# A change to a kernel

A Trainium2 kernel in raw Bass. Each change is traced through the code before it is run; then its result is given, and at the end why.

## The inputs

From the reference program:

~~~python
kernel_name = 'mk_flamingo_gated_d2_seqx_r8_5d1c3a'
~~~

The reference program's inputs, by name, type and shape:

~~~text
x: float32 [64, 64, 256]
ctx_2048: float32 [64, 64, 256]
g_xattn: float32 [2]
g_ffn: float32 [2]
L0_xattn_Wq: float32 [256, 256]
L0_xattn_bq: float32 [256]
L0_xattn_Wk: float32 [256, 256]
L0_xattn_bk: float32 [256]
L0_xattn_Wv: float32 [256, 256]
L0_xattn_bv: float32 [256]
L0_xattn_Wo: float32 [256, 256]
L0_xattn_bo: float32 [256]
L0_ffn_gate_w: float32 [16, 256]
L0_ffn_gate_b: float32 [16]
L0_ffn_w1: float32 [16, 176, 256]
L0_ffn_b1: float32 [16, 176]
L0_ffn_w2: float32 [16, 256, 176]
L0_ffn_b2: float32 [16, 256]
L0_ffn_w3: float32 [16, 176, 256]
L0_ffn_b3: float32 [16, 176]
L0_ffn_ws1: float32 [352, 256]
L0_ffn_bs1: float32 [352]
L0_ffn_ws2: float32 [256, 352]
L0_ffn_bs2: float32 [256]
L0_ffn_ws3: float32 [352, 256]
L0_ffn_bs3: float32 [352]
L1_xattn_w: float32 [256]
L1_xattn_u: float32 [256]
L1_ffn_gate_weight: float32 [64, 256]
L1_ffn_gate_up_weights: float32 [64, 256, 192]
L1_ffn_down_weights: float32 [64, 96, 256]
~~~

## The kernel

This version passes the check below. Parts that the changes do not touch are left out, as marked.

~~~python
from contextlib import ExitStack
import concourse.bass as bass
from concourse import mybir
F32 = mybir.dt.float32
BF16 = mybir.dt.bfloat16
I32 = mybir.dt.int32
U32 = mybir.dt.uint32
ALU = mybir.AluOpType
ACT = mybir.ActivationFunctionType
AX = mybir.AxisListType.X
P = 128
D = 256
KC = D // P
NTOK = 64 * 64
NT = NTOK // P
GT = 4
GS = GT * P
NG = NTOK // GS
HEADS = 16
HD = D // HEADS
TB = P // HD
NN = GS // TB
BR = P // HEADS
BC = NN // BR
SEQ = 64
GB = GS // SEQ
EPS = 1e-5
LOW = -1e38
HS = 352
HSP = [128, 128, 96]
CHOICES = 8
TD = 16
YB = 8
HB = 4
NB = TD // HB
WB = 8
CH1 = CHOICES + 1
META = CHOICES + 2 * CH1
RW = D + META
RS = NB
SUM_ROOM = 8
SUM_ROOM0 = 10
YR = {"a": 13, "b": YB}
IX = 32
FAR = 4096
ROUND = 12582912.0
VT = YB
VE = 2 * VT
class Layer:
    def __init__(self, name, experts, top, hidden, chunks, bias):
        self.name, self.E, self.K, self.H, self.NC, self.bias = name, experts, top, hidden, chunks, bias
        self.MH = hidden // chunks
        self.tiles = -(-(NTOK * top // P + experts - 1) // TD) * TD
        self.up0 = 2 * KC * hidden
        self.W = self.up0 + chunks * D
        self.bits = (experts - 1).bit_length()
L0 = Layer("a", 16, 6, 176, 2, True)
L1 = Layer("b", 64, 8, 96, 1, False)
MT = max(L0.tiles, L1.tiles)
UNITS = KC * NG
GROUP_STEPS = 24
STAGGER = 3
MIX0 = 70
KEYS0 = MIX0 - 6
ROWS0 = MIX0 + 19
# ... lines 66 to 71 stand in the diff
    qkv_d = nc.dram_tensor("qkv_d", (NG, 3, D, GS), F32).ap()
    o_d = nc.dram_tensor("o_d", (NG, D, GS), F32).ap()
    x_d = nc.dram_tensor("x_d", (P, NT * D), F32).ap()
    xs_d = {L.name: nc.dram_tensor(f"xs_{L.name}", (L.tiles * P, RW), F32).ap() for L in (L0, L1)}
    void_d = nc.dram_tensor("void_d", (VE * P, RW), F32).ap()
    y_d = {L.name: nc.dram_tensor(f"y_{L.name}", (NTOK * CHOICES + VE * P, D), F32).ap() for L in (L0, L1)}
    ctx = ExitStack()
    with ctx:
        names = {}
        def sb_in(stack):
            def sb(name, shape, dt=F32):
                names[name] = names.get(name, 0) + 1
                return stack.enter_context(nc.sbuf_tensor(f"{name}_{names[name]}", shape, dt))
            return sb
        def sem(name):
            return ctx.enter_context(nc.semaphore(name))
        sb = sb_in(ctx)
        big = NT * D * 4
        x_res = nc.alloc_sbuf_tensor_at("x_res", [P, NT, D], F32, offset=nc.sbuf_top - big)
        q_room = 3 * HEADS * NN * 4
        q_first = nc.alloc_sbuf_tensor_at("q_pad0", [P, 3 * HEADS, NN], F32, offset=nc.sbuf_top - big - q_room)
        ident = sb("ident", [P, P])
        ones = sb("ones", [P, P])
        ones_h = sb("ones_h", [P, P], BF16)
        before = sb("before", [P, P], BF16)
        tgate = sb("tgate", [P, 4])
        stats = sb("stats", [P, NT, 6])
        mean = sb("mean", [P, NT])
        rstd = sb("rstd", [P, NT])
        mean_v = sb("mean_v", [P, NT])
        tmp_t = sb("tmp_t", [P, NT])
        slot_of = sb("slot_of", [P, NT, CHOICES], I32)
        tile_no = sb("tile_no", [P, MT + HB])
        lane = sb("lane", [P, 1])
        tail = sb("tail", [P, NT, CH1 + 1])
        tile_w = sb("tile_w", [1, MT // 4], I32)
        need_w = sb("need_w", [1, MT // HB], I32)
        first_open = sb("first_open", [P, NG])
        place = {L.name: sb(f"place_{L.name}", [1, 4]) for L in (L0, L1)}
        tile_ef = sb("tile_ef", [P, MT])
        h_y = sb("h_y", [P, YB, D])
        e_xT = h_y[:].rearrange("p (s c a) d -> p s c (a d)", s=2, c=KC)
        ps = ctx.enter_context(nc.psum_tensor("ps", [P, 8, 512], F32))
        with ExitStack() as st:
            s_ = sb_in(st)
            k_diag = [s_(f"k_diag{s}", [P, TB, HEADS, NN]) for s in range(2)]
            k_end = nc.sbuf_base
            v_diag = s_("v_diag", [P, TB, HD, NN])
            bo_row = s_("bo_row", [P, D])
            a_base = nc.sbuf_base
            q_pad = [q_first, s_("q_pad1", [P, 3 * HEADS, NN])]
            probs = s_("probs", [P, 2, BC * P])
            pT_pad = s_("pT_pad", [P, NN, 3 * HEADS])
            o_nm = s_("o_nm", [P, BC * P])
            oT = s_("oT", [P, 2, HEADS, NN])
            smax = s_("smax", [P, BC * TB])
            rsum = s_("rsum", [P, 2, BC * TB])
            assert nc.sbuf_base <= nc.sbuf_top - big - q_room
        with ExitStack() as st:
            s_ = sb_in(st)
            s_("diagonals", [P, (a_base - nc.sbuf_base) // 4])
            n_x = s_("n_x", [P, 2, GT, D])
            a_w = s_("a_w", [P, 3 * KC, D])
            a_b = s_("a_b", [P, 3 * KC])
            a_ctx = s_("a_ctx", [P, 2, KC, GS])
            a_xT = s_("a_xT", [P, 2, KC, GS])
            a_kv = s_("a_kv", [P, 2, 2 * KC, GS])
            a_q = s_("a_q", [P, KC, GS])
            assert nc.sbuf_base <= nc.sbuf_top - big - q_room, (nc.sbuf_base, nc.sbuf_top - big - q_room)
        def routing(s_, E, late=None):
            s_late = late or s_
            r = dict(
                p=s_("r_p", [P, GT, E]), hot=s_("r_hot", [P, GT, E]),
                ge=s_("r_ge", [P, GT, E]), s=s_("r_s", [P, GT, E]), m=s_("r_m", [P, GT, E], BF16),
                t1=s_("r_t1", [P, GT]), t2=s_("r_t2", [P, GT]), val=s_("r_val", [P, GT, CHOICES]),
                idx=s_("r_idx", [P, GT, CHOICES], U32), sl=s_("r_sl", [P, GT, CHOICES]), ie=s_("r_ie", [P, E]),
                cnt=[s_(f"r_cnt{i}", [P, E]) for i in range(2)], K=[s_(f"r_K{i}", [P, E]) for i in range(2)],
                end=[s_(f"r_end{i}", [P, E]) for i in range(2)], off=s_("r_off", [P, E]), base=s_("r_base", [P, E]),
                lim=s_("r_lim", [P, E]), up=s_("r_up", [P, E]), new=s_("r_new", [P, E]), d=s_("r_d", [P, E]),
                dg=s_("r_dg", [P, E]), on=s_("r_on", [P, E]), endc=s_("r_endc", [P, NG]),
                acc=s_late("r_acc", [P, MT]), acc_h=s_late("r_acc_h", [P, MT], BF16), fl=s_late("r_fl", [P, MT]),
                word=s_late("r_word", [1, MT // 4]))
            return r
        with ExitStack() as st:
            s_ = sb_in(st)
            s_("h_x", [P, NB, HB, RW])
            r_l = {"a": routing(s_, L0.E)}
            r_by = s_("r_by", [P, GT, L0.E])
            hot4 = s_("hot4", [P, GT, L0.K, L0.E])
            hot4p = s_("hot4p", [P, GT, L0.K, L0.E])
            r_gb = s_("r_gb", [P, L0.E])
            e_g0 = s_("e_g0", [P, KC, L0.E])
            e_w1 = s_("e_w1", [P, KC, HS])
            e_w3 = s_("e_w3", [P, KC, HS])
            e_w2 = s_("e_w2", [P, 3, D])
            e_b = s_("e_b", [P, 6])
            e_bs2 = s_("e_bs2", [P, D])
            e_z = s_("e_z", [P, 2, 2 * D])
            e_sg = s_("e_sg", [P, 2, GS])
            e_h = s_("e_h", [P, 3, GS])
            d_base = nc.sbuf_base
            d_w = s_("d_w", [P, KC, D])
            d_o = s_("d_o", [P, 2, KC, GS])
            g0_end = nc.sbuf_base
# ... lines 176 to 182 stand in the diff
            with ExitStack() as st1:
                s1 = sb_in(st1)
                h_l = {"b": small(s1, L1)}
                h_xT = s1("h_xT", [P, 2, KC, P])
                h_h = s1("h_h", [P, 2, L1.H])
                h_hT = s1("h_hT", [P, 2, L1.NC, P])
                s_b = s1("s_b", [P, CHOICES // 2 * D])
                s_x = s1("s_x", [P, 2, D])
                w1_base = nc.sbuf_top - L1.E * L1.W * 4 - 256
                assert nc.sbuf_base <= w1_base
                s1("gap1", [P, (w1_base - nc.sbuf_base) // 4])
                w_all1 = s1("w_all1", [P, L1.E * L1.W])
            with ExitStack() as st1:
                s1 = sb_in(st1)
                late_base = [None]
                with ExitStack() as st2:
                    s2 = sb_in(st2)
                    s2("r_room", [P, (8896 + 32) // 4])
                    late_base[0] = nc.sbuf_base
                    h_pair = s2("h_pair", [P, 2, 2 * D])
                    h_l["a"] = small(s2, L0)
                    h_h0 = s2("h_h0", [P, 2, L0.NC, L0.MH + 1])
                    h_y2 = s2("h_y2", [P, YR["a"] - YB, D])
                    k_base = nc.sbuf_base
                    h_c = s2("h_c", [P, 2, L0.K * D])
                    if nc.sbuf_base < d_base:
                        s2("gap2", [P, (d_base - nc.sbuf_base) // 4])
                    h_e = s2("h_e", [P, 2, HB, RW])
                    if nc.sbuf_base < g0_end:
                        s2("gap3", [P, (g0_end - nc.sbuf_base) // 4])
                    b_sel = s2("b_sel", [P, L0.E, P], BF16)
                    b_row = s2("b_row", [P, 2 * L0.H], BF16)
                    with ExitStack() as st3:
                        s3 = sb_in(st3)
                        b_f = s3("b_f", [P, 2, 2 * L0.H])
                        b_h = s3("b_h", [P, 2 * L0.H], BF16)
                    unit_base = nc.sbuf_base
                    w_k = [s2(f"w_k{c}", [P, GB, SEQ + 1]) for c in range(KC)]
                    w_o = [s2(f"w_o{c}", [P, GB, SEQ + 1]) for c in range(KC)]
                    w_a = [s2(f"w_a{c}", [P, GB, SEQ + 1]) for c in range(KC)]
                    w_e = [s2(f"w_e{c}", [P, GB, SEQ + 1]) for c in range(KC)]
                    w_q = [s2("w_q0", [P, GB, SEQ + 1])]
                    w0_base = nc.sbuf_top - big - L0.E * L0.W * 4
                    assert nc.sbuf_base <= w0_base, (nc.sbuf_base, w0_base)
                    if nc.sbuf_base < w0_base:
                        s2("gap4", [P, (w0_base - nc.sbuf_base) // 4])
                    w_all0 = s2("w_all0", [P, L0.E * L0.W])
                    assert nc.sbuf_base == nc.sbuf_top - big
                    xg = s2("xg", [P, XG, GT, D])
                    w_n1 = s2("w_n1", [P, GT, D])
                    w_q.append(s2("w_q1", [P, GB, SEQ + 1]))
                    w_dec = s2("w_dec", [P, KC, GB, SEQ + 1])
                    w_v = s2("w_v", [P, KC, GS])
                    w_xT = s2("w_xT", [P, KC, GS])
                    e_g1 = s2("e_g1", [P, KC, L1.E])
                    w_wu = s2("w_wu", [P, 2 * KC])
                    w_half = s2("w_half", [P, 2 * KC])
                    assert nc.sbuf_base <= nc.sbuf_top, (nc.sbuf_base, nc.sbuf_top)
                with ExitStack() as st2:
                    s2 = sb_in(st2)
                    def late(name, shape, dt=F32):
                        t = nc.alloc_sbuf_tensor_at(name, shape, dt, offset=late_base[0])
                        late_base[0] += -(-shape[1] * (2 if dt == BF16 else 4) // 32) * 32
                        return t
                    r0_base = late_base[0]
                    r_l["b"] = routing(s2, L1.E, late)
                    assert nc.sbuf_base <= r0_base, (nc.sbuf_base, r0_base)
# ... lines 250 to 253 left out
        with ExitStack() as st:
            s_ = sb_in(st)
            s_("h_x", [P, NB, HB, RW])
# ... lines 257 to 259 left out
        x_ring = {"a": [h_e[:, m] for m in range(2)] + [h_x[:, m] for m in range(SL1, NB)],
                  "b": [h_x[:, m] for m in range(NB - 1)]}
# ... lines 262 to 268 left out
        assert sum(void_parts) * VT == L1.tiles
# ... lines 270 to 333 left out
        for L in (L0, L1):
            n = L.name
            lay[n] = dict(
                row_st=row_st if L is L0 else row_st1, slots=NB if L is L0 else SL1,
# ... lines 338 to 343 left out
                s_done=sem(f"s_done{n}"),
                h_done=sem(f"h_done{n}"),
                ht_done=sem(f"ht_done{n}"),
                ht_ready=sem(f"ht_ready{n}") if L is L1 else None,
                d_done=sem(f"d_done{n}"),
                y_done=sem(f"y_done{n}"),
                y_st=y_st, y0=0 if L is L0 else 16 * (L0.tiles // YR["a"]),
            )
        sx_in = sem("sx_in")
        s_done = sem("s_done")
# ... lines 354 to 417 left out
        halves = [h_x[:, NB - 1].rearrange("p j c -> p (j c)")[:, 0:CHOICES // 2 * D], s_b[:]]
# ... lines 419 to 425 left out
        def voids_landed(eng, g):
            eng.wait_ge(void0_st[g % 2], 16 * sum(voids_of(i + 1) - voids_of(i) for i in range(2 + g % 2, g + 1, 2)))
        def voids1_landed(eng, g):
            eng.wait_ge(void1_st[g % 2], void10 + 16 * sum(void_parts[g % 2:g + 1:2]))
# ... lines 430 to 433 left out
        def wait_stage(eng, name):
            eng.wait_ge(stage_done, sum(ended_by[s] for s in stages[:stages.index(name) + 1]))
# ... lines 436 to 438 left out
        def result_buffer(L, i):
            first = len(y_first[L.name])
            return y_first[L.name][i] if i < first else y_ring[L.name][(i - first) % YR[L.name]]
# ... lines 442 to 448 left out
        def results_landed(eng, L, tiles=None):
# ... lines 450 to 456 left out
        def _(sp):
# ... lines 458 to 568 left out
            def token_in(t):
                if t % GT == 0:
                    results_landed(sp, L1, tiles_of_groups(L1, t // GT + 1))
                if t:
                    sp.wait_ge(s_done, t)
# ... lines 574 to 583 left out
            def slots(L):
# ... lines 585 to 589 left out
                if L is L1:
# ... lines 591 to 593 left out
                def dispatched_from(m):
                    if L is L0 and m < 2:
                        sp.wait_ge(op_done, NG)
                    elif L is L0:
                        sp.wait_ge(row_st[m], 16 * GT * L0.K * (NG // NB))
# ... lines 599 to 602 left out
                sp.wait_ge(need_ready, 1 if L is L0 else 2)
                for m in range(-(-(MIX_STEPS + 1) // HB) + nb - 1 if L is L0 else max(n, max(load_at) + 1)):
                    if m < n:
                        if m >= nb:
                            sp.wait_ge(q["t_done"], HB * (m - nb + 1) + (0 if L is L0 else 2))
# ... lines 608 to 613 left out
                    if L is L0:
# ... lines 615 to 620 left out
            def default_copy1(i):
                part = next(k for k in range(NG) if i < sum(void_parts[:k + 1]))
# ... lines 623 to 673 left out
            sp.wait_ge(s_done, NT - GT)
# ... lines 675 to 685 left out
        w_count = {"a": L0.E // 4, "b": L0.E // 4 + sum(-(-(e1 - e0) // WB) for e0, e1 in weight_parts)}
        @block.gpsimd
        def _(pool):
# ... lines 689 to 767 left out
            def store(L, i):
                pool.wait_ge(lay[L.name]["y_done"], i + 1 if L is L0 else i + YB + 1)
                pool.sem_inc(spacer, 1)
                pool.indirect_dma_start(
                    y_d[L.name], bass.IndirectOffsetOnAxis(ap=h_l[L.name]["ix"][:, i % IX:i % IX + 1], axis=0),
                    result_buffer(L, i), None).then_inc(result_stored(L, i), 16)
# ... lines 774 to 788 left out
        def _(pe):
# ... lines 790 to 889 left out
            def turned(L, g):
                pe.wait_ge(g_norm, done[L.name] + g + 1)
                for j in range(GT):
                    for c in range(KC):
                        m = pe.transpose(ps[:, turn_bank[L.name] + c, j * P:(j + 1) * P], h_x[:, g % NB, j, c * P:(c + 1) * P],
# ... lines 895 to 970 left out
            def experts(L, w_all):
                q = lay[L.name]
                h1 = L.H // L.NC
# ... lines 974 to 980 left out
                                         rows[:, s % HB, c * P:(c + 1) * P], ident[:])
                    m.then_inc(q["t_done"], 1)
                def up(i, s, e):
                    pe.wait_ge(q["t_ready"], i + 3)
                    for c in range(KC):
                        m = pe.matmul(ps[:, 2 + s % 2, 0:2 * L.H], h_xT[:, s % 2, c, :],
                                      w_all[:, bass.ds(e * L.W + c * 2 * L.H, 2 * L.H)],
                                      start=(c == 0), stop=(c == KC - 1))
                    m.then_inc(q["u_done"], 1)
                def turn(i, s):
                    pe.wait_ge(q["h_done"], i + 3)
                    for j in range(L.NC):
                        m = pe.transpose(ps[0:h1, 4 + s % 2, j * P:(j + 1) * P],
                                         h_h[:, s % 2, j * h1:(j + 1) * h1], ident[:])
                    m.then_inc(q["ht_done"], 1)
                def down(i, s, e):
                    pe.wait_ge(q["ht_ready"], i + 3)
                    pe.wait_ge(q["y_done"], i + YB - 1)
                    for j in range(L.NC):
                        w = h1 + (1 if L.bias and j == 0 else 0)
                        m = pe.matmul(ps[:, 6 + s % 2, 0:D], h_hT[0:w, s % 2, j, :],
                                      w_all[0:w, bass.ds(e * L.W + L.up0 + j * D, D)],
                                      start=(j == 0), stop=(j == L.NC - 1))
                    m.then_inc(q["d_done"], 1)
                last = [None] * 4
                def body(b, first):
                    known = list(last)
                    for s in range(TD):
                        j = TD * b + s
                        tr(j, s, b)
                        if not (first and s < 3):
                            turn(j - 3, (s - 3) % TD)
                        if not (first and s < 1):
                            up(j - 1, (s - 1) % TD, known[s + 3])
                        if s % 4 == 0:
                            known += four_experts(pe, L, TD // 4 * b + s // 4)
                        if not (first and s < 4):
                            down(j - 4, (s - 4) % TD, known[s])
                    last[:] = known[TD:]
                pe.wait_ge(w_in, 16 * w_count[L.name])
                body(0, True)
                for b in range(1, L.tiles // TD):
                    body(b, False)
                n = L.tiles
                known = last
                turn(n - 3, (n - 3) % TD)
                up(n - 1, (n - 1) % TD, known[3])
                down(n - 4, (n - 4) % TD, known[0])
                turn(n - 2, (n - 2) % TD)
                down(n - 3, (n - 3) % TD, known[1])
                turn(n - 1, (n - 1) % TD)
                down(n - 2, (n - 2) % TD, known[2])
                down(n - 1, (n - 1) % TD, known[3])
            def first_experts():
                q = lay["a"]
                h1 = L0.MH
                def tr(j):
                    nb = len(x_ring["a"])
                    if j % HB == 0:
                        pe.wait_ge(q["x_in"][j // HB % nb], 16 * (j // HB // nb) + 16)
                    for c in range(KC):
                        m = pe.transpose(ps[:, j % 2, c * P:(c + 1) * P],
                                         x_ring["a"][j // HB % nb][:, j % HB, c * P:(c + 1) * P], ident[:])
                    m.then_inc(q["t_done"], 1)
                def turn(i):
                    pe.wait_ge(q["h_done"], i + 1)
                    for k in range(L0.NC):
                        w = h1 + (1 if k == 0 else 0)
# ... lines 1049 to 1057 stand in the diff
                        m = pe.matmul(out_, h_pair[:, i % 2, c * P:(c + 1) * P],
                                      w_all0[:, bass.ds(e * L0.W + c * 2 * L0.H, 2 * L0.H)],
# ... lines 1060 to 1070 stand in the diff
                pe.wait_ge(w_in, 16 * w_count["a"])
                known = []
                for j in range(MIX_STEPS):
                    if 2 <= j < L0.tiles + 6:
                        pe.wait_ge(q["t_ready"], j - 1)
                    if 0 <= j - 2 < L0.tiles:
                        up(j - 2, known[j - 2])
                    if 0 <= j - 6 < L0.tiles:
                        down(j - 6, known[j - 6])
                    if j < L0.tiles:
                        tr(j)
                    if 0 <= j - 4 < L0.tiles:
                        turn(j - 4)
                    if j < L0.tiles and j % 4 == 0:
                        known += four_experts(pe, L0, j // 4)
                    mixing(j)
            bank0, bank1 = MIX_BANKS
            def last_choices_summed():
                pe.wait_ge(k_in, 16)
                pe.wait_ge(lay["a"]["t_ready"], L0.tiles + 4)
                for h in range(2):
                    for k in range(L0.K):
                        m = pe.matmul(ps[:, h, :], ident[:], k_a[:, 2 * h:2 * h + 2, k * D:(k + 1) * D],
                                      start=(k == 0), stop=(k == L0.K - 1))
                m.then_inc(k_done, 1)
            def keys_turned(u):
                g, c = divmod(u, KC)
                pe.wait_ge(wk_xn, g + 1)
                if c == 1:
                    pe.wait_ge(wk_k, u)
                elif u:
                    pe.wait_ge(wk_yu, u)
                for j in range(GT):
                    m = pe.transpose(ps[:, bank0, j * P:(j + 1) * P], w_n1[:, j, c * P:(c + 1) * P], ident[:])
                m.then_inc(wk_tr, 1)
            def states_back(u):
                c = u % KC
                pe.wait_ge(wk_y, u + 1)
                if c == 0:
                    pe.wait_ge(wk_k, u + 2)
                else:
                    pe.wait_ge(wk_yu, u)
                for j in range(GT):
                    m = pe.transpose(ps[:, bank0, j * P:(j + 1) * P], w_y[c][:, j * P:(j + 1) * P], ident[:])
                m.then_inc(wk_yt, 1)
            def rows_turned(g, c):
                if c == 0:
                    pe.wait_ge(g_norm, NG + g + 1)
                    if g:
                        pe.wait_ge(wk_ranked, g)
                else:
                    pe.wait_ge(wk_xT, KC * g + 1)
                for j in range(GT):
                    m = pe.transpose(ps[:, bank1, j * P:(j + 1) * P],
                                     h_x[:, g % SL1, j, c * P:(c + 1) * P], ident[:])
                m.then_inc(g_tr, 1)
            def second_logits(g):
                pe.wait_ge(wk_xT, KC * (g + 1))
                for j in range(GT):
                    for c in range(KC):
                        m = pe.matmul(ps[:, bank1, j * L1.E:(j + 1) * L1.E], w_xT[:, c, j * P:(j + 1) * P],
                                      e_g1[:, c, :], start=(c == 0), stop=(c == KC - 1))
                m.then_inc(g_logit, 1)
            def mixing(j):
                if j == MIX0:
                    pe.wait_ge(wk_in, 48)
                for u, p in units_at(j):
# ... lines 1138 to 1159 left out
        def _(act):
# ... lines 1161 to 1247 left out
            def shared_gate(g, q):
# ... lines 1249 to 1252 left out
                act.activation(e_sg[0:w, n % 2, :], ps[0:w, 4 + 2 * (n % 2), :], ACT.Silu, bias=e_b[0:w, q:q + 1])\
# ... lines 1254 to 1260 left out
            def voids_in(g):
                if g >= 4:
                    voids_landed(act, g - 2)
                for i in range(voids_of(g), voids_of(g + 1)):
                    act.dma_start(default_rows[i], default_tiles[i % 2]).then_inc(void0_st[g % 2], 16)
            voids_in(2)
            deviations(L0, 1)
            turned(L0, 1)
            exponentials_of(L0, 1)
            voids_in(3)
            deviations(L0, 2)
            for g in range(NG):
                if g + 4 < NG:
                    voids_in(g + 4)
                for q in range(3):
                    shared_gate(g, q)
                if g + 2 < NG:
                    turned(L0, g + 2)
                if g + 3 < NG:
                    deviations(L0, g + 3)
                if g + 2 < NG:
                    exponentials_of(L0, g + 2)
            end_stage(act, "G0")
            def experts(L):
                q = lay[L.name]
                h1 = L.H // L.NC
                def tr(i, s):
                    act.wait_ge(q["t_done"], i + 3)
                    act.wait_ge(q["u_done"], i + 1)
                    act.copy(h_xT[:, s % 2].rearrange("p c n -> p (c n)"), ps[:, s % 2, 0:D])\
                       .then_inc(q["t_ready"], 1)
                def gate(i, s):
                    act.wait_ge(q["u_done"], i + 3)
                    act.wait_ge(q["h_done"], i + 1)
                    act.activation(h_l["b"]["sg"][:, s % 2, 0:L.H], ps[:, 2 + s % 2, 0:L.H], ACT.Silu).then_inc(q["s_done"], 1)
                def turn(i, s):
                    act.wait_ge(q["ht_done"], i + 3)
                    act.wait_ge(q["d_done"], i + 1)
                    act.copy(h_hT[0:h1, s % 2, 0:L.NC, :].rearrange("p j n -> p (j n)"),
                             ps[0:h1, 4 + s % 2, 0:L.NC * P]).then_inc(q["ht_ready"], 1)
                def body(b, first):
                    for s in range(TD):
                        j = TD * b + s
                        tr(j, s)
                        if not (first and s < 3):
                            turn(j - 3, (s - 3) % TD)
                        if not (first and s < 1):
                            gate(j - 1, (s - 1) % TD)
                act.preload_act_table(ACT.Silu)
                for b in range(L.tiles // TD):
                    body(b, b == 0)
                n = L.tiles
                turn(n - 3, (n - 3) % TD)
                gate(n - 1, (n - 1) % TD)
                turn(n - 2, (n - 2) % TD)
                turn(n - 1, (n - 1) % TD)
            def first_experts():
                q = lay["a"]
                def pair(j):
                    if j < L0.tiles:
                        act.wait_ge(q["t_done"], j + 1)
                    if j >= 2:
                        act.wait_ge(q["u_done"], min(j - 1, L0.tiles))
                    if j >= 4:
                        act.wait_ge(q["ht_done"], j - 3)
                    if j >= 6:
                        act.wait_ge(q["d_done"], j - 5)
# ... lines 1328 to 1341 stand in the diff
                        results_landed(act, L0, tiles_of_groups(L0, t // GT + 1))
                    if t >= 2:
                        act.wait_ge(t_done, t - 1)
                    act.dma_start(h_c[:, t % 2], y_tok[t // GT, :, t % GT, 0:L0.K * D]).then_inc(t_in[t % 2], 16)
                y_tok = y_d["a"][0:NTOK * CHOICES].rearrange("(g j p k) d -> g p j (k d)", j=GT, p=P, k=CHOICES)
                first_tokens = {}
                for g in range(NG - 1):
                    for i, step in enumerate((0, 0, 6, 9)):
                        first_tokens.setdefault(sums_from(g) + step, []).append(g * GT + i)
                act.preload_act_table(ACT.Silu)
                for j in range(MIX_STEPS):
                    if 0 <= j - 2 < L0.tiles:
                        gate(j - 2)
                    if 0 <= j - 6 < L0.tiles:
                        result(j - 6)
                    if j < L0.tiles + 4:
                        pair(j)
                    if j in first_tokens:
                        for t in first_tokens[j]:
                            token_in(t)
                    mixing(j)
            def part_of(g):
                return slice(g * GT, g * GT + GT)
            def scaled(g, dst, tiles):
                for j in tiles:
                    t = g * GT + j
                    m = act.activation(dst[:, j, 0:D], mixing_group(g)[:, j, :], ACT.Identity, bias=mean[:, t:t + 1],
                                       scale=rstd[:, t:t + 1])
                return m
            def key_deviations(g):
                act.wait_ge(wk_var, g + 1)
                act.activation(rstd[:, part_of(g)], mean_v[:, part_of(g)], ACT.Ln)
                act.drain()
                act.activation(rstd[:, part_of(g)], rstd[:, part_of(g)], ACT.Exp, scale=-0.5).then_inc(wk_std, 1)
            def row_deviations(g):
                act.wait_ge(g_var, NG + g + 1)
                act.activation(rstd[:, part_of(g)], mean_v[:, part_of(g)], ACT.Ln)
                act.drain()
                act.activation(rstd[:, part_of(g)], rstd[:, part_of(g)], ACT.Exp, scale=-0.5).then_inc(g_std, 1)
            def keys_normalised(g, half):
                act.wait_ge(wk_scale, g + 1)
                if g:
                    act.wait_ge(wk_tr, KC * g)
                m = scaled(g, w_n1, (2 * half, 2 * half + 1))
                if half:
                    m.then_inc(wk_xn, 1)
            def rows_normalised(g, half):
                act.wait_ge(g_scale, g + 1)
                m = scaled(g, h_x[:, g % SL1], (2 * half, 2 * half + 1))
                if half:
                    m.then_inc(g_norm, 1)
            def by_batch(bank):
                return ps[:, bank, :].rearrange("p (b t) -> p b t", t=SEQ)
            bank0, bank1 = MIX_BANKS
            def keys_out(u):
                act.wait_ge(wk_tr, u + 1)
                act.copy(w_k[u % KC][:, :, 1:SEQ + 1], by_batch(bank0)).then_inc(wk_k, 1)
            def decays(u):
                c = u % KC
                a, e = w_a[c][:, :, 1:SEQ + 1], w_e[c][:, :, 1:SEQ + 1]
                act.wait_ge(wk_t, u + 1)
                act.activation(a, a, ACT.Exp, bias=w_wu[:, c:c + 1]).then_inc(wk_exp, 1)
                act.activation(e, e, ACT.Exp).then_inc(wk_exp, 1)
            def logarithms(u):
                act.wait_ge(wk_q, u + 1)
                act.activation(w_q[u % KC][:], w_q[u % KC][:], ACT.Ln).then_inc(wk_ln, 1)
            def shares(u):
# ... lines 1409 to 1453 left out
        def _(dve):
            dve.sem_inc(sh_h, 2)
            dve.sem_inc(lay["b"]["y_done"], YB)
            dve.sem_inc(lay["b"]["h_done"], 2)
# ... lines 1458 to 1561 left out
            def normalised_rows(L, g):
                q = lay[L.name]
                part = slice(g * GT, g * GT + GT)
                if g >= NB:
                    dve.wait_ge(q["row_st"][g % NB], 16 * GT * L.K * (g // NB))
                dve.tensor_copy(h_x[:, g % NB, :, RW - CH1 - 1:RW], tail[:, part, :])
# ... lines 1568 to 1570 left out
                for j in range(GT):
                    t = g * GT + j
                    m = dve.tensor_scalar(h_x[:, g % NB, j, 0:D], x_res[:, t, :], mean[:, t:t + 1], rstd[:, t:t + 1],
# ... lines 1574 to 1592 left out
            def first_choices(g):
                r, shape, K = r_l["a"], [P, GT, L0.E], L0.K
                ids = h_x[:, g % NB, :, D:D + CHOICES]
                weights = h_x[:, g % NB, :, D + CHOICES:D + CHOICES + K]
# ... lines 1597 to 1608 left out
                dve.tensor_tensor(hot4[:], r["ie"][:].unsqueeze(1).unsqueeze(1).to_broadcast(four),
                                  h_x[:, g % NB, :, D:D + K].unsqueeze(3).to_broadcast(four), ALU.is_equal)
# ... lines 1611 to 1643 left out
            def slots_of(L, g, parts=(0, 1, 2)):
# ... lines 1645 to 1651 left out
                if 0 in parts:
# ... lines 1653 to 1658 left out
                    if L is L1:
# ... lines 1660 to 1835 left out
            def placed(L, m, nth, h_mw, h_sum, h_ix):
                q = lay[L.name]
                dve.drain()
                if L is L0 and nth >= NB:
                    dve.wait_ge(q["y_done"], HB * (nth - NB + 1))
                dve.reduce_sum(h_sum[:, m].rearrange("p j v -> p (j v)"),
# ... lines 1842 to 1844 left out
                dve.tensor_copy(h_ix[:, at:at + HB], h_sum[:, m, :, 1]).then_inc(q["ix_ready"], 1)
                dve.drain()
            def experts():
                L = L1
                q = lay["b"]
                b = h_l["b"]
                h_ix, h_oh, h_mw, h_sum, h_sg = b["ix"], b["oh"], b["mw"], b["sum"], b["sg"]
                def hidden(i, s):
                    dve.wait_ge(q["ht_done"], i + 1)
                    dve.wait_ge(q["s_done"], i + 1)
                    dve.tensor_tensor(h_h[:, s % 2, 0:L.H], ps[:, 2 + s % 2, L.H:2 * L.H], h_sg[:, s % 2, 0:L.H], ALU.mult)\
                       .then_inc(q["h_done"], 1)
                def result(i, s):
                    result_free(dve, L, i)
                    dve.sem_inc(spacer, 1)
                    dve.wait_ge(q["d_done"], i + 3)
                    dve.tensor_scalar(result_buffer(L, i), ps[:, 6 + s % 2, 0:D],
                                      h_sum[:, s // HB, s % HB, 0:1], None, ALU.mult)\
                       .then_inc(q["y_done"], 1)
                adds_at = {}
                for t, step in sum_at["b"].items():
                    for part in range(SUM_PARTS["b"]):
                        adds_at.setdefault(step + part, []).append((t, part))
                def add_token(t, part):
                    gate = tgate[:, 3:4]
                    x_t = s_x[:, t % 2, :]
                    if part < 2:
                        a = halves[part]
                        dve.wait_ge(s_in[part], s0 + 16 * t + 16)
                        dve.tensor_tensor(a[:, 0:2 * D], a[:, 0:2 * D], a[:, 2 * D:4 * D], ALU.add)
                    elif part == 2:
                        dve.drain()
                        dve.tensor_tensor(halves[0][:, 0:2 * D], halves[0][:, 0:2 * D], halves[1][:, 0:2 * D], ALU.add)
                    elif part == 3:
                        dve.drain()
                        dve.tensor_tensor(halves[0][:, 0:D], halves[0][:, 0:D], halves[0][:, D:2 * D], ALU.add)
                    else:
                        dve.wait_ge(sx_in, 16 * t + 16)
                        dve.drain()
                        dve.scalar_tensor_tensor(x_t, halves[0][:, 0:D], gate, x_t, ALU.mult, ALU.add)\
                           .then_inc(s_done, 1)
                def body(b, first):
                    for s in range(TD):
                        j = TD * b + s
                        if not (first and s < 1):
                            hidden(j - 1, (s - 1) % TD)
                        if not (first and s < 4):
                            result(j - 4, (s - 4) % TD)
                        if s % HB == 0:
                            met(L1, j, h_oh)
                        elif s % HB == 1:
                            picked(L1, j, h_oh, h_mw)
                        elif s % HB == 2:
                            placed(L1, s // HB, j // HB, h_mw, h_sum, h_ix)
                        for t, part in adds_at.get(j, []):
                            add_token(t, part)
                dve.memset(h_oh[:], 1.0)
                dve.drain()
                body(0, True)
                for b in range(1, L.tiles // TD):
                    body(b, False)
                n = L.tiles
                hidden(n - 1, (n - 1) % TD)
                result(n - 4, (n - 4) % TD)
                result(n - 3, (n - 3) % TD)
                result(n - 2, (n - 2) % TD)
                result(n - 1, (n - 1) % TD)
            def first_experts():
                q = lay["a"]
                a = h_l["a"]
                h_ix, h_oh, h_mw, h_sum, h_sg = a["ix"], a["oh"], a["mw"], a["sum"], a["sg"]
                def hidden(i):
                    dve.wait_ge(q["s_done"], i + 1)
# ... lines 1918 to 1925 stand in the diff
                    x_t = mixing_group(t // GT)[:, t % GT, :]
                    if part < 2:
                        half, three = slice(part * 384, part * 384 + 384), slice(768 + part * 384, 1152 + part * 384)
                        dve.wait_ge(t_in[t % 2], 16 * (t // 2) + 16)
                        dve.tensor_tensor(c[:, half], c[:, half], c[:, three], ALU.add)
                    elif part < 4:
                        dve.drain()
                        dve.tensor_tensor(c[:, 0:D], c[:, 0:D], c[:, (part - 1) * D:part * D], ALU.add)
                    elif part == 4:
                        dve.drain()
                        group_in(t // GT)
                        dve.scalar_tensor_tensor(x_t, c[:, 0:D], tgate[:, 2:3], x_t, ALU.mult, ALU.add).then_inc(t_done, 1)
                    else:
                        dve.drain()
                        dve.bn_stats(stats[:, t, :], x_t)
                adds_at = {}
                for t in range(NT - GT):
                    for part in range(6):
                        step = sums_from(t // GT) + 3 + 3 * (t % GT) + part // 2
                        adds_at.setdefault(step, []).append((t, part))
                dve.memset(h_h0[:], 1.0)
                dve.memset(h_oh[:], 1.0)
                no_rows_yet(L1)
                dve.drain()
                for j in range(MIX_STEPS):
                    if 0 <= j - 3 < L0.tiles:
                        hidden(j - 3)
                    if j < L0.tiles:
                        if j % HB == 0:
                            met(L0, j, h_oh)
                        elif j % HB == 1:
                            picked(L0, j, h_oh, h_mw)
                        elif j % HB == 2:
                            placed(L0, j // HB % NB, j // HB, h_mw, h_sum, h_ix)
                    for t, part in adds_at.get(j, []):
                        add_token(t, part)
                    mixing(j)
            def group_in(g):
                dve.wait_ge(xg_in[g % XG], xg0 + 16 * (g // XG) + 16)
            def part_of(g):
                return slice(g * GT, g * GT + GT)
            def stats_of(g):
                for j in range(GT):
                    dve.bn_stats(stats[:, g * GT + j, :], mixing_group(g)[:, j, :])
            def last_choices_added():
                g = NG - 1
                x_now = mixing_group(g).rearrange("p t d -> p (t d)")
                dve.wait_ge(k_done, 1)
                group_in(g)
                dve.scalar_tensor_tensor(x_now, ps[:, 0:2, :].rearrange("p a n -> p (a n)"), tgate[:, 2:3], x_now,
                                         ALU.mult, ALU.add)
                dve.drain()
                stats_of(g)
            def key_scales(g):
                part = part_of(g)
                dve.wait_ge(wk_std, g + 1)
                dve.scalar_tensor_tensor(mean[:, part], mean[:, part], -1.0, rstd[:, part], ALU.mult, ALU.mult)\
                   .then_inc(wk_scale, 1)
            def row_scales(g):
                part = part_of(g)
                dve.wait_ge(g_std, NG + g + 1)
                dve.scalar_tensor_tensor(mean[:, part], mean[:, part], -1.0, rstd[:, part], ALU.mult, ALU.mult)\
                   .then_inc(g_scale, 1)
            def row_tails(g):
                if g >= SL1:
                    dve.wait_ge(row_st1[g % SL1], 16 * GT * L1.K * (g // SL1))
                else:
                    dve.wait_ge(row_st[g], 16 * GT * L0.K * (NG // NB))
# ... lines 1994 to 2129 left out
def kernel(**inputs):
# ... lines 2131 to 2142 left out
    exp0[:, :, 0:L0.up0] = w13.reshape(L0.E, KC, P, 2 * L0.H).transpose(0, 2, 1, 3).reshape(L0.E, P, L0.up0)
    h1 = L0.H // L0.NC
    w2 = a["L0_ffn_w2"].transpose(0, 2, 1)
    for j in range(L0.NC):
# ... lines 2147 to 2150 left out
    gu = a["L1_ffn_gate_up_weights"].reshape(L1.E, KC, P, 2 * L1.H).transpose(0, 2, 1, 3)
    exp1[:, :, 0:L1.up0] = gu.reshape(L1.E, P, L1.up0)
    exp1[:, 0:L1.H, L1.up0:L1.up0 + D] = a["L1_ffn_down_weights"]
# ... lines 2154 to 2175 left out
~~~

## The check

Each version is built for the chip and then run in the instruction-level simulator with its race detector on. The run must end, and the outputs must be finite and agree with the reference within bounds. A version can fail by a data race, a semaphore race, a deadlock, NaN or inf, wrong values, a read of memory that it has not written, or a refusal by the build. The simulator fills memory that was never written with NaN and refuses most reads of bytes that still belong to an earlier tile.

## Change 1, to the kernel above

~~~diff
--- before.py
+++ after.py
@@ -66,6 +66,8 @@
 SEND0 = MIX0 + 42
 XG = 3
 SL1 = 2
+UP_BANKS = (2, 3, 5)
+DOWN_BANK = 4
 MIX_BANKS = (6, 7)
 def flamingo(nc, x, ctxT, gates, wqkvT, bqkv, woT, bo, gate0T, gate0b, exp0, exp0b, sh1T, sh3T, sh2T, shb, bs2,
              wkv_w, wkv_u, gate1T, exp1, out):
@@ -176,7 +178,7 @@
             assert g0_end <= k_end
         def small(s_, L):
             return dict(ix=s_("h_ix", [P, IX], I32), oh=s_("h_oh", [P, HB, CH1]), mw=s_("h_mw", [P, HB, 2, CH1]),
-                        sum=s_("h_sum", [P, NB, HB, 2]), sg=s_("h_sg", [P, 2, L.H]))
+                        sum=s_("h_sum", [P, NB, HB, 2]), sg=s_("h_sg", [P, 3 if L is L0 else 2, L.H]))
         with ExitStack() as st:
             s_ = sb_in(st)
             h_x = s_("h_x", [P, NB, HB, RW])
@@ -1049,9 +1051,9 @@
                         m = pe.transpose(ps[0:w, i % 2, D + k * P:D + (k + 1) * P], h_h0[:, i % 2, k, 0:w], ident[:])
                     m.then_inc(q["ht_done"], 1)
                 def up(i, e):
-                    if i >= 2:
-                        pe.wait_ge(q["h_done"], i - 1)
-                    out_ = ps[:, 2 + i % 2, 0:2 * L0.H]
+                    if i >= 3:
+                        pe.wait_ge(q["h_done"], i - 2)
+                    out_ = ps[:, UP_BANKS[i % 3], 0:2 * L0.H]
                     pe.matmul(out_, b_sel[:].rearrange("p e n -> p (e n)")[:, bass.ds(e * P, P)], b_row[:],
                               start=True, stop=False)
                     for c in range(KC):
@@ -1060,11 +1062,11 @@
                                       start=False, stop=(c == KC - 1))
                     m.then_inc(q["u_done"], 1)
                 def down(i, e):
-                    if i >= 2:
-                        pe.wait_ge(q["y_done"], i - 1)
+                    if i:
+                        pe.wait_ge(q["y_done"], i)
                     for k in range(L0.NC):
                         w = h1 + (1 if k == 0 else 0)
-                        m = pe.matmul(ps[:, 4 + i % 2, 0:D], h_pair[0:w, i % 2, D + k * P:D + (k + 1) * P],
+                        m = pe.matmul(ps[:, DOWN_BANK, 0:D], h_pair[0:w, i % 2, D + k * P:D + (k + 1) * P],
                                       w_all0[0:w, bass.ds(e * L0.W + L0.up0 + k * D, D)],
                                       start=(k == 0), stop=(k == L0.NC - 1))
                     m.then_inc(q["d_done"], 1)
@@ -1328,14 +1330,14 @@
                     act.copy(h_pair[:, j % 2, :], ps[:, j % 2, :]).then_inc(q["t_ready"], 1)
                 def gate(i):
                     act.wait_ge(q["u_done"], i + 1)
-                    if i >= 2:
-                        act.wait_ge(q["h_done"], i - 1)
-                    act.activation(h_l["a"]["sg"][:, i % 2, :], ps[:, 2 + i % 2, 0:L0.H], ACT.Silu).then_inc(q["s_done"], 1)
+                    if i >= 3:
+                        act.wait_ge(q["h_done"], i - 2)
+                    act.activation(h_l["a"]["sg"][:, i % 3, :], ps[:, UP_BANKS[i % 3], 0:L0.H], ACT.Silu).then_inc(q["s_done"], 1)
                 def result(i):
                     result_free(act, L0, i)
                     act.wait_ge(q["ix_ready"], i // HB + 1)
                     act.wait_ge(q["d_done"], i + 1)
-                    act.activation(result_buffer(L0, i), ps[:, 4 + i % 2, 0:D], ACT.Copy,
+                    act.activation(result_buffer(L0, i), ps[:, DOWN_BANK, 0:D], ACT.Copy,
                                    scale=h_l["a"]["sum"][:, i // HB % NB, i % HB, 0:1]).then_inc(q["y_done"], 1)
                 def token_in(t):
                     if t % GT == 0:
@@ -1918,8 +1920,8 @@
                     if i >= 2:
                         dve.wait_ge(q["ht_done"], i - 1)
                     dve.tensor_tensor(h_h0[:, i % 2, :, 0:L0.MH],
-                                      ps[:, 2 + i % 2, L0.H:2 * L0.H].rearrange("p (k n) -> p k n", k=L0.NC),
-                                      h_sg[:, i % 2, :].rearrange("p (k n) -> p k n", k=L0.NC), ALU.mult)\
+                                      ps[:, UP_BANKS[i % 3], L0.H:2 * L0.H].rearrange("p (k n) -> p k n", k=L0.NC),
+                                      h_sg[:, i % 3, :].rearrange("p (k n) -> p k n", k=L0.NC), ALU.mult)\
                        .then_inc(q["h_done"], 1)
                 def add_token(t, part):
                     c = h_c[:, t % 2]
~~~

### Trace

1. The hunks in order.
 - Constants: `UP_BANKS = (2, 3, 5)` and `DOWN_BANK = 4`.
 - `small`: `sg` for L0 grows from 2 to 3 slots of 176 fp32, 1408 to 2112 bytes per partition. L1 keeps 2.
 - PE `up`: bank `UP_BANKS[i % 3]`, wait `h_done >= i - 2` from i = 3.
 - PE `down`: bank 4 always, wait `y_done >= i` from i = 1.
 - ACT `gate`: reads the up bank and writes `sg[i % 3]`, wait `h_done >= i - 2`.
 - ACT `result`: reads bank 4.
 - DVE `hidden`: reads the up bank and `h_sg[:, i % 3]`. `h_h0` stays at `i % 2`.

2. Sizes. L0 has 4096*6/128 + 15 = 207 tiles, rounded up to 208. An up output is 352 fp32 = 1408 bytes, within a 2 KiB bank. A down output is 256 fp32. `UP_BANKS[i % 3]` gives 2, 3, 5, 2, ... The DVE operation has one PSUM input and one SBUF input, which is legal.

3. Can `up` overwrite a bank still being read? `up(3)` returns to bank 2 with `h_done >= 1`, so `hidden(0)` is complete. It had waited on `s_done >= 1`, so `gate(0)` has also read the bank. `up(100)` uses bank 3 (100 % 3 = 1) and waits for 98, which is `hidden(97)`, the last user of bank 3. `up(207)` uses bank 2 and waits for 205, `hidden(204)`. Both readers are covered by `pe.wait_ge(q["h_done"], i - 2)`.

4. Can ACT and DVE collide within one up bank? `gate(i)` waits on `u_done >= i + 1` and `hidden(i)` on `s_done >= i + 1`. The bank passes PE, ACT, DVE in turn. While DVE reads tile i, ACT may read tile i+1 in another member of (2, 3, 5), and PE may write tile i+2 in the third. The Trainium skill's PSUM page says that different banks do not collide. `sg[i % 3]` was last read by `hidden(i - 3)`, which `gate`'s wait for i - 2 covers. Slot 2 is first written by `gate(2)` before `hidden(2)` reads it.

5. Is one down bank protected? `down(0)` writes bank 4. `result(0)` waits for `d_done >= 1` and reads it, raising `y_done` to 1. `down(1)` waits for 1. `down(207)` waits for 207, so `result(206)` is complete. The L0 `y_done` is raised by `result` alone in the printed lines; the initial `sem_inc` concerns `lay["b"]`. No pair touches bank 4 unordered.

6. Does the tighter down wait form a cycle? PE step j runs `up(j-2)`, `down(j-6)`, `tr(j)`, `turn(j-4)`. `down(j-6)` needs `result(j-7)`, in ACT step j-1. That result needs `down(j-7)` from PE step j-1, already issued. The preceding `gate(j-3)` needs `up(j-3)` from PE step j-1 and `hidden(j-6)` from DVE step j-3. `pair(j-2)` needs `tr(j-2)`, `up(j-4)`, `turn(j-6)`, and `down(j-8)`, all from PE step j-2. At j = 7: `down(1)` needs `result(0)` in ACT step 6, which needs `down(0)` from PE step 6. At j = 213: `down(207)` needs `result(206)` in ACT step 212, which needs `down(206)` from PE step 212. No printed edge points forward.

7. Can token work on ACT close the cycle? ACT step j-2 may run `token_in(t)` with `t_done >= t - 1`. Token 2 of a group is issued at offset 6, and token 0 is added on DVE at offset 3 + 4//2 = 5. Token 3 is issued at 9, with token 1 added at 8. These are earlier DVE steps. The new wait makes PE step j depend on ACT `mixing(j-2)`, where `mixing(j-3)` sufficed before. PE has already issued `mixing(j-1)` by then, so a cycle would need ACT mixing to wait for PE work two steps later. The ACT `mixing` body is left out; no printed line does that. `placed(nth)` waits for `y_done >= 4*(nth-3)`, thus `result(4*nth-13)`, far behind DVE step 4*nth+2.

8. Did another buffer rely on the stricter old `h_done` wait in `up`? `h_h0[i % 2]` is protected by `dve.wait_ge(q["ht_done"], i - 1)`. `h_pair[i % 2]` is refilled by `pair(i+2)`, which waits on `u_done >= i + 1`, and its hidden half waits on `d_done`. Banks 0 and 1 are guarded by PE's `t_ready >= j - 1`. None used the removed margin.

9. Is bank 5 free at its first new use? Earlier it was first written by `down(1)` at step 7; now by `up(2)` at step 4, with no `h_done` wait but with `t_ready >= 3`, so ACT is past its G0 work. The G0 readers of bank 5 and PE's stage waits are left out. Banks 2 and 3 are entered under the same or weaker local waits by `up(0)` and `up(1)`, but that alone says nothing about bank 5. `four_experts` depends on expert numbers that routing finished; its body too is left out. No printed reader of bank 5 remains pending.

10. The hand-over to L1. Tile 207 now uses bank 2, where L1 `up(0)` also writes. L1's ACT work follows `result(207)`, which needs `down(207)`, which needs `t_ready >= 212`. `pair(211)` waits on `ht_done >= 208`, `turn(207)` on `h_done >= 208`. So `hidden(207)` is over before L1 refills the bank. `last_choices_summed` uses only banks 0 and 1 and waits for `t_ready` 212.

11. Space. Offsets relative to the start of `h_x`, with 32-byte padding, are formed from the listed shapes. `h_x` is 18048 and `r_room` ends at 26976; `h_pair` adds 4096, giving 31072. The old `small` is 704 + 1408 = 2112, the new one 2816, giving 33888. `h_h0` adds 1440 (35328), `h_y2` 5120 (40448 = `k_base`), `h_c` 12288 (52736), `h_e` 9024 (61760).

12. The G0 side: routing for 16 experts is 6112 (24160), `r_by` 256, the two `hot4` 3072, `r_gb` 64, `e_g0` 128 (27680). `e_w1` and `e_w3` add 5632, `e_w2` 3072, `e_b` 32, `e_bs2` 1024, `e_z` 4096, `e_sg` 4096, `e_h` 6144: `d_base` = 51776. `d_w` and `d_o` add 10240: `g0_end` = 62016. The new `h_e` end, 61760, is 256 below it, so `gap3` shrinks from 960 to 256 bytes and `b_sel` onward do not move. The `w0_base` assert is unaffected.

13. Do the moved buffers alias anything new? `h_e` now starts at 52736 instead of 52032, still inside `d_w` (51776 to 53824), and its first load waits on `op_done`. `h_c` already ended inside `d_w`. `h_h0` straddled `e_w3` and `e_w2`; it now lies in `e_w2` alone. `h_y2` still covers `e_w2` through `e_z`. The placement of `k_a` is left out; a 24576-byte tensor at `k_base` would end at 65024, inside `b_sel` (62016 to 66112), as its old end 64320 was. The waits for L1 weight pieces over this area are left out.

14. Weighing. Every new bank or slot reuse has a matching wait, and the growth is absorbed by a gap. The riskiest new access is `down(i)` into the single bank 4, closed by `pe.wait_ge(q["y_done"], i)` without a printed cycle. The residual risk is in the left-out mixing, G0 and weight-prefetch waits. The forecast is that the version passes.

Verdict before the run: it passes the check (chance of passing: 88 in 100).

### Result

The version passed the check. It also gave the right result on a Trainium2 chip.

## Why change 1 passed

A near version failed with a data race:

~~~text
PsumBankConflict: PSUM bank conflict (core 0): Activation READ(ps) and the earlier PE WRITE(ps) both use PSUM bank 4, partitions 0-31, and nothing orders them: the earlier instruction is PE instruction #1851 and engine Activation is only synchronized with PE instructions through #1842.
Prior Instruction I-8466 :  PE Matmult out=[dt.float32@ps_set+2304:[[4096, 128], [1, 256]]] in=[dt.float32@w_all0_1_set:R[PE_tmp_8464][[19456, 88], [1, 256]], dt.float32@h_pair_1_set+896:[[1024, 88], [1, 128]]] start_tensor_calc=False stop_tensor_calc=True tile_size=(128, 128) tile_position=(0, 0)  update:S[d_donea]++1
[cut]
~~~

From that version to this one:

~~~diff
--- before.py
+++ after.py
@@ -1063,9 +1063,9 @@
                     m.then_inc(q["u_done"], 1)
                 def down(i, e):
-                    if i >= 2:
-                        pe.wait_ge(q["y_done"], i - 1)
+                    if i:
+                        pe.wait_ge(q["y_done"], i)
                     for k in range(L0.NC):
                         w = h1 + (1 if k == 0 else 0)
-                        m = pe.matmul(ps[:, DOWN_BANK, i % 2 * D:(i % 2 + 1) * D], h_pair[0:w, i % 2, D + k * P:D + (k + 1) * P],
+                        m = pe.matmul(ps[:, DOWN_BANK, 0:D], h_pair[0:w, i % 2, D + k * P:D + (k + 1) * P],
                                       w_all0[0:w, bass.ds(e * L0.W + L0.up0 + k * D, D)],
                                       start=(k == 0), stop=(k == L0.NC - 1))
@@ -1338,5 +1338,5 @@
                     act.wait_ge(q["ix_ready"], i // HB + 1)
                     act.wait_ge(q["d_done"], i + 1)
-                    act.activation(result_buffer(L0, i), ps[:, DOWN_BANK, i % 2 * D:(i % 2 + 1) * D], ACT.Copy,
+                    act.activation(result_buffer(L0, i), ps[:, DOWN_BANK, 0:D], ACT.Copy,
                                    scale=h_l["a"]["sum"][:, i // HB % NB, i % HB, 0:1]).then_inc(q["y_done"], 1)
                 def token_in(t):
~~~

Packing `down` into one bank is where the near version broke: without a tighter wait, PE can write tile i while ACT is still evacuating tile i-1. In this version `pe.wait_ge(q["y_done"], i)` makes `down(i)` wait until `result(i - 1)` has completed. `act.wait_ge(q["d_done"], i + 1)` gives the opposite order.

The near version kept `pe.wait_ge(q["y_done"], i - 1)`, which only guarantees `result(i - 2)`, and put odd and even tiles in the two column halves of bank 4. Its message names a PE write at `ps_set+2304`, which is 4*512 + 256, the odd half. `h_pair_1_set+896` is 512 + 256 + 128, so this is k = 1 of an odd tile. The ACT partner is likely the `result` of the even tile before it; the message does not give its index.

The deciding rule is in the message and the PSUM skill page: two engines must be ordered per bank and quadrant, and disjoint columns do not help. The old wait was enough in the kernel before the change because `4 + i % 2` put neighbouring tiles in different banks. The up side holds through three banks, three `sg` slots and `h_done >= i - 2`.

The trace in hindsight. The forecast was right. Step 5 decided it: `y_done >= i` completes `result(i - 1)` before `down(i)`, up to `down(207)` waiting for 207. Step 6 showed that this tighter wait adds no printed cycle, and steps 3 and 4 close the three up banks.



The byte sums recount to 61760 for the new `h_e` end and 62016 for `g0_end`. Step 7 rested on the left-out ACT mixing, step 9 on left-out G0 readers and stage waits, and step 13 on the left-out `k_a` placement and weight waits. The simulator pass settles these for the checker; the chip run shows only a right result there.

To carry over. When alternating PSUM tiles are merged into one bank, recount the writer's wait so that the previous tile's reader has completed; separate column halves do not replace that wait.
